# A change to a kernel

A Trainium2 kernel in raw Bass. Each change is traced through the code before it is run; then its result is given, and at the end why.

## The inputs

From the reference program:

~~~python
kernel_name = 'mk_conv_seq_d1_conv_nhwc192_r2_188ace'
~~~

The reference program's inputs, by name, type and shape:

~~~text
x: float32 [8, 64, 64, 96]
L0_conv_u_w: float32 [288, 96]
L0_conv_u_b: float32 [288]
L0_conv_v_w: float32 [288, 96]
L0_conv_v_b: float32 [288]
L0_conv_o_w: float32 [96, 288]
L0_conv_o_b: float32 [96]
L0_conv_rpe1_pos_w: float32 [256, 1]
L0_conv_rpe1_pos_b: float32 [256]
L0_conv_rpe1_lw: float32 [3, 256, 256]
L0_conv_rpe1_lb: float32 [3, 256]
L0_conv_rpe1_out_w: float32 [288, 256]
L0_conv_rpe1_out_b: float32 [288]
L0_conv_rpe2_pos_w: float32 [256, 1]
L0_conv_rpe2_pos_b: float32 [256]
L0_conv_rpe2_lw: float32 [3, 256, 256]
L0_conv_rpe2_lb: float32 [3, 256]
L0_conv_rpe2_out_w: float32 [288, 256]
L0_conv_rpe2_out_b: float32 [288]
~~~

## The kernel

This version passes the check below.

~~~python
import itertools
import concourse.bass as bass
from concourse import mybir
from contextlib import ExitStack
IMAGES, HEIGHT, WIDTH, E = 8, 64, 64, 96
D = 288
RPE, LAYERS = 256, 3
EPS = 1e-8
P = 128
H = P // 2
NB = 4
STEPS = HEIGHT // 2
HALVES = IMAGES // NB
ALL_STEPS = HALVES * STEPS
KE = E + 1
NCH = D // E
UNIT = 8
UNITS = D // UNIT
RC = RPE // P
TOK = NB * P
CH = 4
CHUNKS = STEPS // CH
PAIRS = 4
NORM_STEPS = 2
STAGES = 3
YSETS = 3
EARLY = 256
ROOT_GUESS = 0x1FBD1DF5
def tno_kernel(nc, x, x_eT, u_wT, u_b, v_wT, v_b, o_wT, o_b, pos_w, pos_b, lwT, lb, out_wT, out_b, out):
    f32, f32r, i32 = mybir.dt.float32, mybir.dt.float32r, mybir.dt.int32
    ALU, ACT, AX = mybir.AluOpType, mybir.ActivationFunctionType, mybir.AxisListType
    ctx = ExitStack()
    with ctx:
        base = -(-nc.sbuf_base // 32) * 32
        def place(name, shape, offset, dtype=f32):
            return nc.alloc_sbuf_tensor_at(name, shape, dtype, offset=base + offset)
        V_BYTES = STEPS * D * NB * 4
        v = place("v", [P, STEPS * NB, D], 0)
        w_raw = place("w_raw", [KE, 2, D], 0)
        x_all = place("x_all", [P, STEPS, NB, E], V_BYTES - STEPS * NB * E * 4)
        R0 = 79104
        r_lw = place("r_lw", [P, 2, LAYERS, RC, RPE], R0)
        r_ow = place("r_ow", [P, 2, RC, D], R0 + 12288)
        r_ob = place("r_ob", [1, 2, D], R0 + 16896)
        V = V_BYTES
        U_BYTES = D * NB * 4
        u_in = place("u_in", [P, CH, NB, D], V)
        x_e = place("x_e", [E, 2, TOK], V + 18432)
        x_e1 = place("x_e1", [E, CH, TOK], V + 18432)
        XHL = [22528, 28160]
        xh = [place(f"xh{k}", [KE, TOK], V + XHL[k], f32r) for k in range(2)]
        xl = [place(f"xl{k}", [KE, TOK], V + XHL[k] + 2048, f32r) for k in range(2)]
        xa = [place(f"xa{k}", [P, NB, E], V + (26624, 32256)[k]) for k in range(2)]
        u_out = place("u_out", [P, NB, D], V + 33792)
        g = place("g", [KE, 2, NCH, TOK], V + 38400, f32r)
        g1 = [place(f"g1{k}", [KE, 2, NCH, TOK], V + 26624 + 12288 * k, f32r) for k in range(2)]
        stage = [place(f"stage{k}", [P, 2, H, UNIT], V + (9216, 46592, 13824)[k]) for k in range(STAGES)]
        toepA = [place(f"toepA{k}", [P, UNIT, H], V + (50688, 28160)[k]) for k in range(2)]
        vt = [place(f"vt{k}", [P, UNIT, P], V + 38400 + 4096 * k) for k in range(2)]
        r_diag = place("r_diag", [P, 2, P], V + 33792)
        r_pos = place("r_pos", [P, P], V + 34816)
        r_ones = place("r_ones", [P, P], V + 35328)
        r_posi = place("r_posi", [P, P], V + 35840, i32)
        r_h = place("r_h", [P, 2, RC, P], V + 38400)
        r_sq = place("r_sq", [P, 2, RC, P], V + 40448)
        r_in = place("r_in", [P, 2, RC, P], V + 42496)
        x_sq = place("x_sq", [P, CH * NB, E], V + 44544)
        r_a = place("r_a", [P, 2, D], V + 50688)
        r_pw = place("r_pw", [P, 2, 2, RC], V + 52992)
        r_lb = place("r_lb", [P, 2, LAYERS, RC], V + 53024)
        K = V + 53120
        wv = place("wv", [KE, 2, D], K, f32r)
        wu = place("wu", [KE, 2, D], K + 2304, f32r)
        wo = place("wo", [KE, 2, NCH, E], K + 4608, f32r)
        ident = place("ident", [P, P], K + 6912)
        swap = place("swap", [P, P], K + 7424)
        rn = place("rn", [P, ALL_STEPS * NB], K + 7936)
        x_n = place("x_n", [P, NORM_STEPS * NB, E], K + 8960)
        wo_raw = place("wo_raw", [KE, NCH, E], K + 8960)
        n_tmp = place("n_tmp", [P, 3, CH * NB + 2], K + 12032)
        assert base + K + 12256 <= nc.sbuf_usable_end
        ps = ctx.enter_context(nc.psum_tensor("ps", [P, 8, 512], f32))
        X_BANK, O_BANK, Y_BANK = 6, 7, 4
        VT_BANK = 4
        SET_BANK = [0, 2, 6]
        u_dram = nc.dram_tensor("u_dram", (HALVES, STEPS, P, D * NB), f32, kind="Internal").ap()
        a_dram = nc.dram_tensor("a_dram", (2, UNITS, P, UNIT), f32, kind="Internal").ap()
        def sem(name):
            return ctx.enter_context(nc.semaphore(name))
        x_all_loaded = sem("x_all_loaded")
        weights_loaded, wo_loaded, wo_split = sem("weights_loaded"), sem("wo_loaded"), sem("wo_split")
        w_split = sem("w_split")
        pos_loaded, rpe_loaded = sem("pos_loaded"), sem("rpe_loaded")
        zeroed, consts_ready, positions = sem("zeroed"), sem("consts_ready"), sem("positions")
        dve_chain, norm_chain = sem("dve_chain"), sem("norm_chain")
        rpe_squared, rpe_summed, rpe_diag = sem("rpe_squared"), sem("rpe_summed"), sem("rpe_diag")
        rpe_spread, rpe_normed, rpe_layer = sem("rpe_spread"), sem("rpe_normed"), sem("rpe_layer")
        a_ready, a_stored = sem("a_ready"), sem("a_stored")
        xn_loaded, squared, norms_summed, norms_ready = (
            sem("xn_loaded"), sem("squared"), sem("norms_summed"), sem("norms_ready"))
        xa_loaded = [sem(f"xa_loaded{k}") for k in range(2)]
        x_scaled, x_transposed, xh_ready, xl_ready = (
            sem("x_scaled"), sem("x_transposed"), sem("xh_ready"), sem("xl_ready"))
        projected, silu_done = sem("projected"), sem("silu_done")
        rows_set, g_rows_set = sem("rows_set"), sem("g_rows_set")
        ua_stored = [sem(f"ua_stored{k}") for k in range(2)]
        ub_stored = sem("ub_stored")
        u_loaded = [sem(f"u_loaded{k}") for k in range(CH)]
        ug_part, ug_ready, y_transposed = sem("ug_part"), sem("ug_ready"), sem("y_transposed")
        gh_ready, gl_ready = sem("gh_ready"), sem("gl_ready")
        o_projected, o_ready = sem("o_projected"), sem("o_ready")
        xe_loaded = [[sem(f"xe_loaded{h}{k}") for k in range((2, CH)[h])] for h in range(2)]
        o_stored = [[sem(f"o_stored{h}{k}") for k in range((2, CH)[h])] for h in range(2)]
        stage_loaded = [sem(f"stage_loaded{k}") for k in range(STAGES)]
        toepA_ready = sem("toepA_ready")
        vt_transposed, vt_ready = sem("vt_transposed"), sem("vt_ready")
        a_done, rows_half, conv_done = sem("a_done"), sem("rows_half"), sem("conv_done")
        y_nat, y_cross = sem("y_nat"), sem("y_cross")
        def wait(engine, semaphore, count):
            if isinstance(count, int) and count <= 0:
                return
            engine.wait_ge(semaphore, count)
        def chunks(engine, body, alone=1, after=None, tail=2):
            for c in range(alone):
                body(c, c == 0, False)
            if after:
                after()
            with engine.Fori(alone, CHUNKS - tail) as c:
                body(c, False, False)
            for c in range(CHUNKS - tail, CHUNKS):
                body(c, False, c == CHUNKS - 1)
        def conv_through(engine, half, unit):
            engine.wait_ge(y_nat, UNITS * half + unit + 1)
            engine.wait_ge(y_cross, 2 * (UNITS * half + unit + 1))
        block = ctx.enter_context(nc.Block())
        @block.sync
        def _(sp):
            def rows_of(half, step, steps, i):
                j, first = step // (STEPS // 2), STEPS * half + 2 * (step % (STEPS // 2))
                return x[first:first + 2 * steps].rearrange("s (q c) (j i e) -> j i c (s q) e", q=2, j=2, i=2)[j, i]
            def tokens_of(array, half, step):
                j, first = step // (STEPS // 2), STEPS * half + 2 * (step % (STEPS // 2))
                return array[first:first + 2].rearrange("s e (j m) -> j e s m", j=2)[j]
            def load_x_all(c):
                wait(sp, x_all_loaded, 32 * c)
                for i in range(2):
                    sp.dma_start(x_all[H * i:H * i + H, CH * c:CH * (c + 1)].rearrange("p s n e -> p (s n) e"),
                                 rows_of(0, CH * c, CH, i)).then_inc(x_all_loaded, 16)
            load_x_all(0)
            sp.dma_start(r_pw[:, 0], pos_w).then_inc(pos_loaded, 16)
            sp.dma_start(r_pw[:, 1], pos_b).then_inc(pos_loaded, 16)
            sp.dma_start(w_raw[0:E, 0], v_wT).then_inc(weights_loaded, 16)
            sp.dma_start(w_raw[E:KE, 0], v_b).then_inc(weights_loaded, 16)
            sp.dma_start(w_raw[0:E, 1], u_wT).then_inc(weights_loaded, 16)
            sp.dma_start(w_raw[E:KE, 1], u_b).then_inc(weights_loaded, 16)
            load_x_all(1)
            sp.dma_start(r_lb[:], lb).then_inc(rpe_loaded, 16)
            for n in range(2):
                sp.dma_start(r_lw[:, n], lwT[n].rearrange("l (c p) o -> p l c o", p=P)).then_inc(rpe_loaded, 16)
                sp.dma_start(r_ow[:, n], out_wT[n].rearrange("(c p) o -> p c o", p=P)).then_inc(rpe_loaded, 16)
                sp.dma_start(r_ob[0:1, n], out_b[n:n + 1, :]).then_inc(rpe_loaded, 16)
            for c in range(2, CHUNKS):
                load_x_all(c)
            sp.dma_start(wo_raw[0:E], o_wT.rearrange("(k c) e -> c k e", c=E)).then_inc(wo_loaded, 16)
            sp.dma_start(wo_raw[E:KE, 0], o_b).then_inc(wo_loaded, 16)
            def store_a():
                sp.wait_ge(a_ready, 2)
                for n in range(2):
                    sp.dma_start(a_dram[n].rearrange("u k c -> k u c"),
                                 r_a[:, n].rearrange("p (u c) -> p u c", c=UNIT)).then_inc(a_stored, 16)
            def load_norms(j):
                wait(sp, norms_summed, CHUNKS + j)
                for i in range(2):
                    sp.dma_start(x_n[H * i:H * i + H], rows_of(1, NORM_STEPS * j, NORM_STEPS, i)).then_inc(xn_loaded, 16)
            def load_xa(t, r):
                for i in range(2):
                    sp.dma_start(xa[r % 2][H * i:H * i + H], rows_of(1, t, 1, i)).then_inc(xa_loaded[r % 2], 16)
            def load_u(half, t, r):
                sp.dma_start(u_in[:, r % CH].rearrange("p n c -> p (n c)"),
                             u_dram[half, bass.ds(t, 1)].rearrange("s p m -> p (s m)")).then_inc(u_loaded[r % CH], 16)
            def store_u(half, t, source, stored):
                sp.wait_ge(silu_done, PAIRS * (STEPS * half + t) + PAIRS)
                sp.dma_start(u_dram[half, bass.ds(t, 1)].rearrange("s p m -> p (s m)"),
                             source.rearrange("p n c -> p (n c)")).then_inc(stored, 16)
            def load_xe(half, t, r):
                k = r % (2, CH)[half]
                sp.dma_start((x_e, x_e1)[half][:, k].rearrange("e (s m) -> e s m", s=2), tokens_of(x_eT, half, t)
                             ).then_inc(xe_loaded[half][k], 16)
            def store_out(half, t, r):
                k = r % (2, CH)[half]
                sp.wait_ge(o_ready, STEPS * half + t + 1)
                sp.dma_start(tokens_of(out, half, t), (x_e, x_e1)[half][:, k].rearrange("e (s m) -> e s m", s=2)
                             ).then_inc(o_stored[half][k], 16)
            def load_stage(half, n):
                k = n % STAGES
                if n >= STAGES:
                    sp.wait_ge(toepA_ready, UNITS * half + n - STAGES + 1)
                    sp.wait_ge(conv_done, 2 * (UNITS * half + n - STAGES + 1))
                src = a_dram[0, n]
                runs = bass.AP(src.tensor, src.offset, [[UNIT, H], [UNITS * P * UNIT, 2], [1, H * UNIT]])
                for i in range(2):
                    sp.dma_start(stage[k][H * i:H * i + H].rearrange("p a k c -> p a (k c)"), runs
                                 ).then_inc(stage_loaded[k], 16)
            def after_networks():
                store_a()
                sp.wait_ge(a_stored, 32)
                load_stage(0, 0)
            def phase_a(c, first, last):
                for r in range(CH):
                    store_u(0, CH * c + r, u_in[:, r % 2], ua_stored[r % 2])
            for c in range(CHUNKS):
                if c == LAYERS + 1:
                    after_networks()
                phase_a(c, c == 0, c == CHUNKS - 1)
            def phase_c(half):
                extra = {}
                if half == 0:
                    sp.wait_ge(norms_summed, CHUNKS)
                    load_stage(0, 1)
                    load_stage(0, 2)
                    sp.wait_ge(wo_split, 4)
                    load_norms(0)
                    extra[12] = lambda: load_norms(1)
                    extra[24] = lambda: load_norms(2)
                else:
                    sp.wait_ge(y_transposed, NCH * STEPS)
                    load_stage(1, 2)
                    sp.wait_ge(o_projected, STEPS)
                    load_stage(1, 1)
                for n in range(STAGES, UNITS):
                    load_stage(half, n)
                    if n in extra:
                        extra[n]()
                    if n == 4:
                        for k in range(2):
                            if half == 0:
                                sp.wait_ge(ua_stored[k], 16 * (STEPS // 2))
                            else:
                                sp.wait_ge(ub_stored, 16 * STEPS)
                            load_u(half, k, k)
                    if n == 6:
                        if half:
                            for k in range(2):
                                sp.wait_ge(o_stored[0][k], 16 * (STEPS // 2))
                        else:
                            load_xa(0, 0)
                        for k in range((2, CH)[half]):
                            load_xe(half, k, k)
                if half == 0:
                    load_xa(1, 1)
                sp.wait_ge(toepA_ready, UNITS * half + UNITS)
                sp.wait_ge(conv_done, 2 * UNITS * (half + 1) - 4)
                load_u(half, 2, 2)
                sp.wait_ge(conv_done, 2 * UNITS * (half + 1))
                load_u(half, 3, 3)
            def phase_b0():
                def body(c, first, last):
                    for r in range(CH):
                        t = CH * c + r
                        if not (first and r == 0) and not (last and r > 0):
                            sp.wait_ge(y_transposed, NCH * t)
                            load_u(0, t + 3, r + 3)
                        if not (last and r >= CH - 2):
                            sp.wait_ge(x_transposed, STEPS + t + 1)
                            load_xa(t + 2, r)
                        if not first or r >= 2:
                            sp.wait_ge(o_stored[0][r % 2], 32 * c + 16 * (r // 2))
                            load_xe(0, t, r)
                        if not (first and r == 0):
                            store_out(0, t - 1, r + 1)
                        if r % 2 and not (isinstance(c, int) and 2 * c + r // 2 + 3 >= CHUNKS * 2):
                            load_norms(2 * c + (r // 2 + 3))
                        store_u(1, t, u_out, ub_stored)
                for c in range(CHUNKS):
                    body(c, c == 0, c == CHUNKS - 1)
                sp.wait_ge(y_transposed, NCH * (STEPS - 1))
                load_stage(1, 0)
                store_out(0, STEPS - 1, STEPS - 1)
            def phase_b1():
                def body(c, first, last):
                    for r in range(CH):
                        t = CH * c + r
                        if not (first and r == 0) and not (last and r > 0):
                            sp.wait_ge(y_transposed, NCH * STEPS + NCH * t)
                            load_u(1, t + 3, r + 3)
                        if not (first and r < CH - 1) and not (last and r == CH - 1):
                            up = (r + 1) // CH
                            sp.wait_ge(o_stored[1][(r + 1) % CH], 16 * c + 16 * up)
                            load_xe(1, t + 1, r + 1)
                        if not first or r >= 2:
                            store_out(1, t - 2, r + 2)
                for c in range(CHUNKS):
                    body(c, c == 0, c == CHUNKS - 1)
                for t in range(STEPS - 2, STEPS):
                    store_out(1, t, t)
            phase_c(0)
            phase_b0()
            phase_c(1)
            phase_b1()
            for k in range(2):
                sp.wait_ge(o_stored[0][k], 16 * (STEPS // 2))
            for k in range(CH):
                sp.wait_ge(o_stored[1][k], 16 * (STEPS // CH))
        @block.gpsimd
        def _(pool):
            nc.gpsimd.memset(ident[:], 0.0).then_inc(zeroed, 1)
            nc.gpsimd.memset(r_ones[:], 1.0).then_inc(zeroed, 1)
            pool.wait_ge(zeroed, 2)
            nc.gpsimd.affine_select(out=ident[:], in_=ident[:], compare_op=ALU.not_equal, fill=1.0, base=0,
                                    pattern=[[-1, P]], channel_multiplier=1).then_inc(consts_ready, 1)
            nc.gpsimd.iota(r_posi[:], pattern=[[-1, P]], base=WIDTH - 1, channel_multiplier=0).then_inc(positions, 1)
            pool.wait_ge(positions, 1)
            nc.gpsimd.tensor_copy(r_pos[:], r_posi[:]).then_inc(positions, 1)
            def scale(xs, source, r):
                factor = rn[:, bass.ds(xs * NB, NB)].unsqueeze(2).to_broadcast([P, NB, E])
                nc.gpsimd.tensor_tensor(out=xa[r % 2][:], in0=source, in1=factor, op=ALU.mult).then_inc(x_scaled, 1)
            def scale_a0(t, c, r):
                pool.wait_ge(norms_ready, c + 1)
                wait(pool, x_transposed, t - 1)
                scale(t, x_all[:, bass.ds(t, 1)].rearrange("p s n e -> p (s n) e"), r)
            def scale_a1(t, loads, pair, r):
                pool.wait_ge(norms_ready, CHUNKS + pair + 1)
                pool.wait_ge(xa_loaded[r % 2], 32 * loads)
                scale(STEPS + t, xa[r % 2][:], r)
            def square(source, target):
                nc.gpsimd.tensor_tensor(out=target, in0=source, in1=source, op=ALU.mult).then_inc(squared, 1)
            def square_a0(c, r):
                if r == 0:
                    pool.wait_ge(x_all_loaded, 32 * (c + 1))
                    wait(pool, norms_summed, c)
                square(x_all[:, bass.ds(CH * c + r, 1)].rearrange("p s n e -> p (s n) e"),
                       x_sq[:, NB * r:NB * (r + 1)])
            def square_a1(j):
                pool.wait_ge(xn_loaded, 32 * (j + 1))
                square(x_n[:], x_n[:])
            for r in range(2):
                square_a0(0, r)
            for r in range(CH - 2):
                square_a0(1, r)
            def phase_a(c, first, last):
                for r in range(CH):
                    scale_a0(CH * c + r, c, r)
                    if first and r == 0:
                        for k in range(2):
                            nc.gpsimd.tensor_copy(swap[:, H * k:H * k + H], ident[:, H - H * k:P - H * k]
                                                  ).then_inc(consts_ready, 1)
                        square_a0(1, CH - 2)
                        square_a0(1, CH - 1)
                    if not (isinstance(c, int) and c >= CHUNKS - 2):
                        for k in ((), (0,), (1,), (2, 3))[r]:
                            square_a0(c + 2, k)
            chunks(pool, phase_a)
            for j in range(3):
                square_a1(j)
            scale_a1(0, 1, 0, 0)
            def gate(half, t, r, loads, start=0, end=D):
                pool.wait_ge(u_loaded[r % CH], 16 * CHUNKS * half + 16 * loads)
                tile = u_in[:, r % CH, :, start:end]
                return nc.gpsimd.tensor_tensor(
                    out=tile, in0=tile, in1=v[:, bass.ds(t * NB, NB), start:end], op=ALU.mult)
            def open_b(half):
                conv_through(pool, half, EARLY // UNIT - 1)
                gate(half, 0, 0, 1, 0, EARLY).then_inc(ug_part, 1)
                conv_through(pool, half, UNITS - 1)
                pool.wait_ge(ug_part, half + 1)
                gate(half, 0, 0, 1, EARLY, D).then_inc(ug_ready, 1)
            open_b(0)
            scale_a1(1, 1, 0, 1)
            def body0(c, first, last):
                for r in range(CH):
                    t = CH * c + r
                    if not (last and r == CH - 1):
                        gate(0, t + 1, r + 1, c + 1 + (r + 1) // CH).then_inc(ug_ready, 1)
                    if not (last and r >= CH - 2):
                        scale_a1(t + 2, 2 * c + (r // 2 + 2), 2 * c + (r // 2 + 1), r)
                    if r % 2 and not (isinstance(c, int) and 2 * c + r // 2 + 3 >= 2 * CHUNKS):
                        square_a1(2 * c + (r // 2 + 3))
            chunks(pool, body0)
            open_b(1)
            def body1(c, first, last):
                for r in range(CH):
                    if not (last and r == CH - 1):
                        gate(1, CH * c + (r + 1), r + 1, c + 1 + (r + 1) // CH).then_inc(ug_ready, 1)
            chunks(pool, body1)
        @block.scalar
        def _(act):
            def high_x(xs, r, bank=X_BANK):
                act.wait_ge(x_transposed, xs + 1)
                wait(act, projected, PAIRS * (xs - 1))
                nc.scalar.copy(xh[r % 2][0:E], ps[0:E, bank]).then_inc(xh_ready, 1)
            def silu(xs, pair, target):
                act.wait_ge(projected, PAIRS * xs + (pair + 1))
                b = 2 * (pair % 2)
                nc.scalar.activation(target, ps[:, b:b + 2, 0:D], ACT.Silu).then_inc(silu_done, 1)
            def silu_v(half, t, pair):
                if half:
                    act.wait_ge(ug_ready, t + 1)
                silu(STEPS * half + t, pair, v[:, bass.ds(t * NB + 2 * pair, 2)])
            def silu_u(half, t, pair, tile, stored, count):
                wait(act, stored, count)
                silu(STEPS * half + t, 2 + pair, tile[:, 2 * pair:2 * pair + 2])
            def high_g(m, k, bank, tile, free):
                act.wait_ge(y_transposed, NCH * m + (k + 1))
                wait(act, o_projected, free)
                nc.scalar.copy(tile[0:E, 0, k], ps[0:E, bank]).then_inc(gh_ready, 1)
            high_x(0, 0)
            def phase_a(c, first, last):
                for r in range(CH):
                    t = CH * c + r
                    if not (last and r == CH - 1):
                        high_x(t + 1, r + 1)
                    for pair in range(2):
                        silu_v(0, t, pair)
                    for pair in range(2):
                        silu_u(0, t, pair, u_in[:, r % 2], ua_stored[r % 2], 32 * c + 16 * (r // 2))
            chunks(act, phase_a)
            def phase_c(half):
                def evacuate_vt(n):
                    N = UNITS * half + n
                    act.wait_ge(vt_transposed, N + 1)
                    wait(act, conv_done, 2 * (N - 1))
                    nc.scalar.copy(vt[n % 2][:], ps[:, VT_BANK:VT_BANK + 2].rearrange("p b (c m) -> p (b c) m", m=P)
                                   ).then_inc(vt_ready, 1)
                def evacuate_y(n):
                    act.wait_ge(conv_done, 2 * (UNITS * half + n + 1))
                    nc.scalar.copy(v[:, :, UNIT * n:UNIT * n + NB],
                                   ps[:, SET_BANK[n % YSETS]].rearrange("p (c m) -> p m c", m=P)).then_inc(y_nat, 1)
                evacuate_vt(0)
                evacuate_vt(1)
                for n in range(UNITS):
                    evacuate_y(n)
                    if n + 2 < UNITS:
                        evacuate_vt(n + 2)
                    elif n + 2 == UNITS and half == 0:
                        high_x(STEPS, 0, VT_BANK)
            def body0(c, first, last):
                for r in range(CH):
                    t = CH * c + r
                    start = first and r == 0
                    if not start and not (last and r == CH - 1):
                        high_x(STEPS + t + 1, r + 1)
                    banks = [Y_BANK + (NCH * r + k) % 2 for k in range(NCH)]
                    if start:
                        for pair in range(2):
                            silu_v(1, t, pair)
                    for k in range(2):
                        high_g(t, k, banks[k], g, t)
                    if not start:
                        for pair in range(2):
                            silu_v(1, t, pair)
                    high_g(t, 2, banks[2], g, t)
                    for pair in range(2):
                        silu_u(1, t, pair, u_out, ub_stored, 16 * t)
                    if start:
                        high_x(STEPS + 1, 1)
            def body1(c, first, last):
                for r in range(CH):
                    t = CH * c + r
                    for k in range(NCH):
                        high_g(STEPS + t, k, NCH * (r % 2) + k, g1[r % 2], 0 if first and r < 2 else STEPS + t - 1)
            phase_c(0)
            chunks(act, body0)
            phase_c(1)
            chunks(act, body1)
        @block.vector
        def _(dve):
            links = [0]
            def link(instruction):
                links[0] += 1
                instruction.then_inc(dve_chain, 1)
                dve.wait_ge(dve_chain, links[0])
            def inverse(total, root, inv):
                ts, stt = nc.vector.tensor_scalar, nc.vector.scalar_tensor_tensor
                steps = [lambda: ts(root.bitcast(i32), total.bitcast(i32), 1, None, ALU.logical_shift_right),
                         lambda: ts(root.bitcast(i32), root.bitcast(i32), float(ROOT_GUESS), None, ALU.add)]
                for _ in range(3):
                    steps += [lambda: nc.vector.reciprocal(inv, root),
                              lambda: stt(out=inv, in0=inv, scalar=0.5, in1=total, op0=ALU.mult, op1=ALU.mult),
                              lambda: stt(out=root, in0=root, scalar=0.5, in1=inv, op0=ALU.mult, op1=ALU.add)]
                return steps + [lambda: ts(root, root, EPS, None, ALU.add)]
            for k in range(2):
                nc.vector.memset(xh[k][E:KE].bitcast(f32), 1.0).then_inc(rows_set, 1)
                nc.vector.memset(xl[k][E:KE].bitcast(f32), 0.0).then_inc(rows_set, 1)
            dve.wait_ge(x_all_loaded, 32)
            for r in (2, 3):
                nc.vector.tensor_tensor(out=x_sq[:, NB * r:NB * (r + 1)], in0=x_all[:, r], in1=x_all[:, r],
                                        op=ALU.mult).then_inc(squared, 1)
            dve.wait_ge(pos_loaded, 2 * 16)
            dve.wait_ge(positions, 2)
            for n in range(2):
                for c in range(RC):
                    last = nc.vector.tensor_scalar(r_h[:, n, c], r_pos[:], r_pw[:, 0, n, c:c + 1],
                                                   r_pw[:, 1, n, c:c + 1], ALU.mult, ALU.add)
            link(last)
            def norms(first_step, steps, batch, layer=None):
                cols = steps * NB
                wide = cols if layer is None else cols + 2
                total, root, inv = (n_tmp[:, k, 0:wide] for k in range(3))
                small = [lambda: nc.vector.tensor_scalar(total[:, 0:cols], total[:, 0:cols], 1.0 / E, None, ALU.mult)]
                small += inverse(total, root, inv)
                small += [lambda: nc.vector.reciprocal(rn[:, bass.ds(first_step * NB, cols)], root[:, 0:cols])]
                links = len(small) - 1
                def piece(k):
                    if k == 0:
                        dve.wait_ge(norms_summed, batch + 1)
                        if layer is not None:
                            dve.wait_ge(rpe_summed, layer + 1)
                            nc.vector.tensor_scalar(total[:, cols:wide], ps[:, 7, 0:2 * P:P], 1.0 / RPE, None, ALU.mult)
                    else:
                        dve.wait_ge(norm_chain, links * batch + k)
                    small[k]().then_inc(norm_chain if k < links else norms_ready, 1)
                    if k == links and layer is not None:
                        link(nc.vector.reciprocal(inv[:, cols:wide], root[:, cols:wide]))
                        for n in range(2):
                            nc.vector.tensor_scalar(r_diag[:, n], ident[:], inv[:, cols + n:cols + n + 1], None,
                                                    ALU.mult).then_inc(rpe_diag, 1)
                return [lambda k=k: piece(k) for k in range(len(small))]
            def sum_squares(steps, x2, batch, squares):
                dve.wait_ge(squared, squares)
                nc.vector.reduce_sum(n_tmp[:, 0, 0:steps * NB], x2, axis=AX.X).then_inc(norms_summed, 1)
            def sum_a0(c):
                sum_squares(CH, x_sq[:], c, CH * (c + 1))
            def sum_a1(j):
                sum_squares(NORM_STEPS, x_n[:], CHUNKS + j, CH * CHUNKS + j + 1)
            def norms_a0(c, layer=None):
                return norms(CH * c, CH, c, layer)
            def norms_a1(j):
                return norms(STEPS + NORM_STEPS * j, NORM_STEPS, CHUNKS + j)
            def run(pieces):
                for piece in pieces:
                    piece()
            def rpe_square():
                nc.vector.tensor_tensor(out=r_sq[:], in0=r_h[:], in1=r_h[:], op=ALU.mult).then_inc(rpe_squared, 1)
            def rpe_norm(layer):
                dve.wait_ge(rpe_spread, layer + 1)
                for c in range(RC):
                    nc.vector.scalar_tensor_tensor(out=r_in[:, :, c], in0=r_h[:, :, c], scalar=0.0,
                                                   in1=ps[:, 4, 0:2 * P].rearrange("p (n k) -> p n k", n=2),
                                                   op0=ALU.max, op1=ALU.mult).then_inc(rpe_normed, 1)
            def rpe_finish(layer):
                if layer == 0:
                    dve.wait_ge(rpe_loaded, 7 * 16)
                dve.wait_ge(rpe_layer, layer + 1)
                for n in range(2):
                    if layer == LAYERS:
                        nc.vector.tensor_copy(r_a[:, n], ps[:, 4 + n, 0:D]).then_inc(a_ready, 1)
                    else:
                        for c in range(RC):
                            last = nc.vector.tensor_scalar(
                                r_h[:, n, c], ps[:, 5, (RC * n + c) * P:(RC * n + c + 1) * P],
                                r_lb[:, n, layer, c:c + 1], None, ALU.add)
                if layer < LAYERS:
                    link(last)
                    rpe_square()
            def low_x(xs, r, bank=X_BANK):
                dve.wait_ge(xh_ready, xs + 1)
                nc.vector.tensor_tensor(out=xl[r % 2][0:E], in0=ps[0:E, bank], in1=xh[r % 2][0:E].bitcast(f32),
                                        op=ALU.subtract).then_inc(xl_ready, 1)
            sum_a0(0)
            run(norms_a0(0))
            rpe_square()
            dve.wait_ge(weights_loaded, 4 * 16)
            for n, w in enumerate((wv, wu)):
                nc.vector.tensor_copy(w[:, 0], w_raw[:, n]).then_inc(w_split, 1)
                dve.wait_ge(w_split, 2 * n + 1)
                nc.vector.tensor_tensor(out=w[:, 1], in0=w_raw[:, n], in1=w[:, 0].bitcast(f32), op=ALU.subtract
                                        ).then_inc(w_split, 1)
            low_x(0, 0)
            def phase_a(c, first, last):
                networks = isinstance(c, int) and c <= LAYERS
                for r in range(CH):
                    if not (last and r == CH - 1):
                        low_x(CH * c + (r + 1), r + 1)
                    if r == 0 and not last:
                        pieces = norms_a0(c + 1, c if networks else None)
                    if r < 2 and not last:
                        half_way = len(pieces) // 2
                        run(pieces[half_way * r:half_way * (r + 1)])
                    if networks and r == 2:
                        rpe_norm(c)
                    if networks and r == 3:
                        rpe_finish(c)
                    if r == 3 and not (isinstance(c, int) and c >= CHUNKS - 2):
                        sum_a0(c + 2)
            sum_a0(1)
            chunks(dve, phase_a, LAYERS + 1)
            dve.wait_ge(wo_loaded, 2 * 16)
            for n, (w, raw) in enumerate(((wo[0:E], wo_raw[0:E]), (wo[E:KE, :, 0:1], wo_raw[E:KE, 0:1]))):
                nc.vector.tensor_copy(w[:, 0], raw).then_inc(wo_split, 1)
                dve.wait_ge(wo_split, 2 * n + 1)
                nc.vector.tensor_tensor(out=w[:, 1], in0=raw, in1=w[:, 0].bitcast(f32), op=ALU.subtract).then_inc(wo_split, 1)
            def phase_c(half):
                def toeplitz(n):
                    dve.wait_ge(stage_loaded[n % STAGES], 32 * ((UNITS // STAGES) * half + n // STAGES + 1))
                    nc.vector.tensor_copy(toepA[n % 2][:], stage[n % STAGES][:, 0].rearrange("p k c -> p c k")[:, :, ::-1]
                                          ).then_inc(toepA_ready, 1)
                def evacuate_crossed(n):
                    for k in range(2):
                        to, of = slice(H * k, H * k + H), slice(H - H * k, P - H * k)
                        nc.vector.tensor_copy(
                            v[to, :, UNIT * n + NB:UNIT * n + UNIT],
                            ps[of, SET_BANK[n % YSETS] + 1].rearrange("p (c m) -> p m c", m=P)
                        ).then_inc(y_cross, 1)
                toeplitz(0)
                if half:
                    add_x(0, STEPS - 1, STEPS - 1, 16 * (STEPS // 2))
                dve.wait_ge(projected, PAIRS * STEPS * (half + 1))
                toeplitz(1)
                for n in range(UNITS):
                    if n + 2 < UNITS:
                        dve.wait_ge(a_done, 2 * (UNITS * half + n + 1))
                        toeplitz(n + 2)
                    dve.wait_ge(conv_done, 2 * (UNITS * half + n + 1))
                    evacuate_crossed(n)
                    if half == 0 and n in (6, 16):
                        sum_a1((n - 6) // 10)
                        run(norms_a1((n - 6) // 10))
                    if half == 0 and n == UNITS - 2:
                        low_x(STEPS, 0, VT_BANK)
            def set_rows(half, tiles):
                dve.wait_ge(conv_done, 2 * UNITS * (half + 1))
                for tile in tiles:
                    for k, value in enumerate((1.0, 0.0)):
                        nc.vector.memset(tile[E:KE, k, 0].bitcast(f32), value).then_inc(g_rows_set, 1)
            def low_g(m, k, bank, tile):
                dve.wait_ge(gh_ready, NCH * m + (k + 1))
                nc.vector.tensor_tensor(out=tile[0:E, 1, k], in0=ps[0:E, bank], in1=tile[0:E, 0, k].bitcast(f32),
                                        op=ALU.subtract).then_inc(gl_ready, 1)
            def add_x(half, t, r, loads):
                k = r % (2, CH)[half]
                tile = (x_e, x_e1)[half][:, k]
                dve.wait_ge(xe_loaded[half][k], loads)
                dve.wait_ge(o_projected, STEPS * half + t + 1)
                bank = O_BANK if half == 0 else 6 + r % 2
                nc.vector.tensor_tensor(out=tile, in0=ps[0:E, bank], in1=tile, op=ALU.add).then_inc(o_ready, 1)
            def body0(c, first, last):
                for r in range(CH):
                    t = CH * c + r
                    start = first and r == 0
                    if not start and not (last and r == CH - 1):
                        low_x(STEPS + t + 1, r + 1)
                    banks = [Y_BANK + (NCH * r + k) % 2 for k in range(NCH)]
                    between = iter(())
                    if r % 2 == 0 and not last:
                        j = 2 * c + (r // 2 + 2)
                        sum_a1(j)
                        between = iter(norms_a1(j))
                    low_g(t, 0, banks[0], g)
                    run(itertools.islice(between, 2))
                    low_g(t, 1, banks[1], g)
                    if not start:
                        add_x(0, t - 1, r + 1, 32 * c + 16 * ((r - 1) // 2) + 16)
                    run(itertools.islice(between, 6))
                    low_g(t, 2, banks[2], g)
                    run(between)
                    if start:
                        low_x(STEPS + 1, 1)
            def body1(c, first, last):
                for r in range(CH):
                    t = CH * c + r
                    if not first or r >= 2:
                        add_x(1, t - 2, r + 2, 16 * c + (16 if r >= 2 else 0))
                    for k in range(NCH):
                        low_g(STEPS + t, k, NCH * (r % 2) + k, g1[r % 2])
            phase_c(0)
            set_rows(0, [g])
            for tile, value in ((xh[1], 1.0), (xl[1], 0.0)):
                nc.vector.memset(tile[E:KE].bitcast(f32), value).then_inc(rows_set, 1)
            chunks(dve, body0)
            phase_c(1)
            set_rows(1, g1)
            chunks(dve, body1)
            for t in range(STEPS - 2, STEPS):
                add_x(1, t, t, 16 * CHUNKS)
        @block.tensor
        def _(pe):
            def rpe_part(layer, r):
                if r == 0:
                    if layer == 0:
                        pe.wait_ge(rpe_loaded, 7 * 16)
                        pe.wait_ge(zeroed, 2)
                    pe.wait_ge(rpe_squared, layer + 1)
                    for n in range(2):
                        for c in range(RC):
                            last = nc.tensor.matmul(ps[:, 7, n * P:(n + 1) * P], r_sq[:, n, c], r_ones[:],
                                                    start=(c == 0), stop=(c == RC - 1))
                    last.then_inc(rpe_summed, 1)
                elif r == 2:
                    pe.wait_ge(rpe_diag, 2 * (layer + 1))
                    for n in range(2):
                        last = nc.tensor.matmul(ps[:, 4, n * P:(n + 1) * P], r_ones[:], r_diag[:, n],
                                                start=True, stop=True)
                    last.then_inc(rpe_spread, 1)
                elif r == 3:
                    pe.wait_ge(rpe_normed, RC * (layer + 1))
                    for n in range(2):
                        if layer < LAYERS:
                            for o in range(RC):
                                for c in range(RC):
                                    last = nc.tensor.matmul(ps[:, 5, (RC * n + o) * P:(RC * n + o + 1) * P],
                                                            r_lw[:, n, layer, c, o * P:(o + 1) * P], r_in[:, n, c],
                                                            start=(c == 0), stop=(c == RC - 1))
                        else:
                            for c in range(RC):
                                nc.tensor.matmul(ps[:, 4 + n, 0:D], r_in[:, n, c], r_ow[:, n, c],
                                                 start=(c == 0), stop=False)
                            last = nc.tensor.matmul(ps[:, 4 + n, 0:D], r_ones[0:1], r_ob[0:1, n], start=False, stop=True)
                    last.then_inc(rpe_layer, 1)
            SPLIT = ((0, 0), (1, 0), (0, 1))
            def transpose_x(xs, r, bank=X_BANK):
                pe.wait_ge(x_scaled, xs + 1)
                wait(pe, xl_ready, xs)
                for n in range(NB):
                    last = nc.tensor.transpose(ps[0:E, bank, n * P:(n + 1) * P], xa[r % 2][:, n], ident[:])
                last.then_inc(x_transposed, 1)
            def project(xs, r, pair):
                pe.wait_ge(xl_ready, xs + 1)
                wait(pe, silu_done, PAIRS * xs + (pair - 1))
                w = (wv, wu)[pair // 2]
                for n in range(2 * (pair % 2), 2 * (pair % 2) + 2):
                    for k, (xp, wp) in enumerate(SPLIT):
                        last = nc.tensor.matmul(ps[:, n, 0:D], (xh, xl)[xp][r % 2][:, n * P:(n + 1) * P],
                                                w[:, wp], start=(k == 0), stop=(k == len(SPLIT) - 1))
                last.then_inc(projected, 1)
            def transpose_g(half, t, r, k, bank, free):
                m = STEPS * half + t
                pe.wait_ge(ug_ready, m + 1)
                wait(pe, gl_ready, free)
                columns = ps[0:E, bank].rearrange("p (s i q c) -> p s q i c", s=2, i=2, q=2)
                for n in range(NB):
                    last = nc.tensor.transpose(columns[:, n // 2, n % 2], u_in[:, r % CH, n, k * E:(k + 1) * E], ident[:])
                last.then_inc(y_transposed, 1)
            def project_out(m, tile, bank, free, which=range(NCH)):
                for k in which:
                    if k == 0:
                        wait(pe, o_ready, free)
                    pe.wait_ge(gl_ready, NCH * m + (k + 1))
                    rows = KE if k == 0 else E
                    for s, (gp, wp) in enumerate(SPLIT):
                        last = nc.tensor.matmul(ps[0:E, bank], wo[0:rows, wp, k], tile[0:rows, gp, k],
                                                start=(k + s == 0), stop=(k == NCH - 1 and s == len(SPLIT) - 1))
                    if k == NCH - 1:
                        last.then_inc(o_projected, 1)
            pe.wait_ge(consts_ready, 1)
            transpose_x(0, 0)
            pe.wait_ge(rows_set, 4)
            pe.wait_ge(w_split, 4)
            def phase_a(c, first, last):
                for r in range(CH):
                    t = CH * c + r
                    if not (last and r == CH - 1):
                        transpose_x(t + 1, r + 1)
                    if isinstance(c, int) and c <= LAYERS:
                        rpe_part(c, r)
                    for pair in range(PAIRS):
                        project(t, r, pair)
            chunks(pe, phase_a, LAYERS + 1)
            def phase_c(half):
                def transpose_v(n):
                    N = UNITS * half + n
                    wait(pe, vt_ready, N)
                    for c in range(UNIT):
                        last = nc.tensor.transpose(
                            ps[:, VT_BANK + c // NB, (c % NB) * P:(c % NB + 1) * P],
                            v[:, :, UNIT * n + c],
                            (ident, swap)[c // NB][:])
                    last.then_inc(vt_transposed, 1)
                def along_columns(n):
                    N = UNITS * half + n
                    pe.wait_ge(toepA_ready, N + 1)
                    if n >= YSETS:
                        conv_through(pe, half, n - YSETS)
                    bank = SET_BANK[n % YSETS]
                    for c in range(NB):
                        for k, h, b in ((0, 0, 0), (1, 1, 0), (0, 1, 1), (1, 0, 1)):
                            of, to, ch = slice(H * k, H * k + H), slice(H * h, H * h + H), NB * b + c
                            last = nc.tensor.matmul(ps[to, bank + b, c * P:(c + 1) * P], toepA[n % 2][of, ch],
                                                    v[of, :, UNIT * n + ch],
                                                    start=(c == 0), stop=False, skip_group_check=True)
                            if c == NB - 1 and b:
                                last.then_inc(a_done, 1)
                def along_rows(n, part):
                    N = UNITS * half + n
                    if part == 0:
                        pe.wait_ge(vt_ready, N + 1)
                        pe.wait_ge(stage_loaded[n % STAGES], 32 * ((UNITS // STAGES) * half + n // STAGES + 1))
                    else:
                        pe.wait_ge(rows_half, 2 * (N + 1))
                    bank = SET_BANK[n % YSETS]
                    for c in range(NB):
                        for j in range(2):
                            rows, b = slice(H * j, H * j + H), (j + part) % 2
                            ch = NB * b + c
                            last = nc.tensor.matmul(ps[:, bank + b, c * P + H * j:c * P + H * j + H],
                                                    vt[n % 2][rows, ch], stage[n % STAGES][rows, 1, :, ch][:, ::-1],
                                                    start=False, stop=True, skip_group_check=True)
                            if c == NB - 1:
                                last.then_inc((rows_half, conv_done)[part], 1)
                pe.wait_ge(silu_done, PAIRS * STEPS * (half + 1) - 2)
                transpose_v(0)
                for n in range(UNITS):
                    if n == 0:
                        pe.wait_ge(silu_done, PAIRS * STEPS * (half + 1) - 1)
                    elif n == 1:
                        pe.wait_ge(silu_done, PAIRS * STEPS * (half + 1))
                    elif n == 2:
                        wait(pe, o_ready, STEPS * half)
                    along_columns(n)
                    if n:
                        along_rows(n - 1, 1)
                    if n + 1 < UNITS:
                        transpose_v(n + 1)
                    elif half == 0:
                        pe.wait_ge(vt_ready, UNITS)
                        transpose_x(STEPS, 0, VT_BANK)
                    along_rows(n, 0)
                along_rows(UNITS - 1, 1)
            def body0(c, first, last):
                for r in range(CH):
                    t = CH * c + r
                    xs = STEPS + t
                    start = first and r == 0
                    banks = [Y_BANK + (NCH * r + k) % 2 for k in range(NCH)]
                    if start:
                        conv_through(pe, 0, UNITS - 2)
                        for pair in range(2):
                            project(xs, r, pair)
                        conv_through(pe, 0, UNITS - 1)
                    elif not (last and r == CH - 1):
                        transpose_x(xs + 1, r + 1)
                    for k in range(2):
                        transpose_g(0, t, r, k, banks[k], 0 if start else NCH * t + (k - 1))
                    if not start:
                        if first and r == 1:
                            pe.wait_ge(rows_set, 6)
                        for pair in range(2):
                            project(xs, r, pair)
                    transpose_g(0, t, r, 2, banks[2], NCH * t + 1)
                    project(xs, r, 2)
                    if start:
                        pe.wait_ge(g_rows_set, 2)
                    project_out(t, g, O_BANK, t, range(2))
                    project(xs, r, 3)
                    project_out(t, g, O_BANK, t, (2,))
                    if start:
                        transpose_x(xs + 1, 1)
            def body1(c, first, last):
                for r in range(CH):
                    t = CH * c + r
                    if first and r == 0:
                        conv_through(pe, 1, UNITS - 1)
                    for k in range(NCH):
                        transpose_g(1, t, r, k, NCH * (r % 2) + k, 0 if first and r < 2 else NCH * (STEPS - 2) + NCH * t + (k + 1))
                    if first and r == 1:
                        pe.wait_ge(g_rows_set, 6)
                    if not (first and r == 0):
                        project_out(STEPS + t - 1, g1[(r + 1) % 2], 6 + (r + 1) % 2, 0 if first and r < 3 else STEPS + t - 2)
            phase_c(0)
            chunks(pe, body0)
            phase_c(1)
            chunks(pe, body1)
            project_out(ALL_STEPS - 1, g1[1], 7, ALL_STEPS - 2)
def kernel(**inputs):
    import numpy as _np
    import concourse.bacc as _bacc
    from concourse import mybir as _mybir
    from concourse.bass_utils import run_bass_kernel_spmd as _run
    get = {k.replace("L0_conv_", ""): _np.asarray(a) for k, a in inputs.items()}
    both = lambda name: _np.stack([get["rpe1_" + name], get["rpe2_" + name]])
    x = get["x"].reshape(HALVES, NB, STEPS, 2, WIDTH, E).transpose(0, 2, 3, 4, 1, 5)
    arrays = {
        "x": x.reshape(ALL_STEPS, P, NB * E),
        "x_eT": x.transpose(0, 1, 5, 4, 2, 3).reshape(ALL_STEPS, E, TOK),
        "u_wT": get["u_w"].T, "u_b": get["u_b"].reshape(1, D),
        "v_wT": get["v_w"].T, "v_b": get["v_b"].reshape(1, D),
        "o_wT": get["o_w"].T, "o_b": get["o_b"].reshape(1, E),
        "pos_w": both("pos_w").reshape(2, RC, P).transpose(2, 0, 1),
        "pos_b": both("pos_b").reshape(2, RC, P).transpose(2, 0, 1),
        "lwT": both("lw").transpose(0, 1, 3, 2), "lb": both("lb").reshape(2, LAYERS, RC, P).transpose(3, 0, 1, 2),
        "out_wT": both("out_w").transpose(0, 2, 1), "out_b": both("out_b"),
    }
    nc = _bacc.Bacc("TRN2", target_bir_lowering=False, num_devices=1)
    ins, args = {}, []
    for name, a in arrays.items():
        a = _np.ascontiguousarray(a)
        ins[f"in_{name}"] = a
        args.append(nc.dram_tensor(f"in_{name}", a.shape, _mybir.dt.from_np(a.dtype), kind="ExternalInput").ap())
    args.append(nc.dram_tensor("out_0", (ALL_STEPS, E, TOK), _mybir.dt.float32, kind="ExternalOutput").ap())
    tno_kernel(nc, *args)
    r = _run(nc, [ins], core_ids=[0])
    y = _np.asarray(r.results[0]["out_0"]).reshape(HALVES, STEPS, E, NB, 2, WIDTH)
    return _np.ascontiguousarray(y.transpose(0, 3, 1, 4, 5, 2)).reshape(IMAGES, HEIGHT, WIDTH, E)
~~~

## The check

Each version is built for the chip and then run in the instruction-level simulator with its race detector on. The run must end, and the outputs must be finite and agree with the reference within bounds. A version can fail by a data race, a semaphore race, a deadlock, NaN or inf, wrong values, a read of memory that it has not written, or a refusal by the build. The simulator fills memory that was never written with NaN and refuses most reads of bytes that still belong to an earlier tile.

## Change 1, to the kernel above

~~~diff
--- before.py
+++ after.py
@@ -159,8 +159,7 @@
                 sp.dma_start(r_lw[:, n], lwT[n].rearrange("l (c p) o -> p l c o", p=P)).then_inc(rpe_loaded, 16)
                 sp.dma_start(r_ow[:, n], out_wT[n].rearrange("(c p) o -> p c o", p=P)).then_inc(rpe_loaded, 16)
                 sp.dma_start(r_ob[0:1, n], out_b[n:n + 1, :]).then_inc(rpe_loaded, 16)
-            for c in range(2, CHUNKS):
-                load_x_all(c)
+            load_x_all(2)
             sp.dma_start(wo_raw[0:E], o_wT.rearrange("(k c) e -> c k e", c=E)).then_inc(wo_loaded, 16)
             sp.dma_start(wo_raw[E:KE, 0], o_b).then_inc(wo_loaded, 16)
             def store_a():
@@ -206,6 +205,8 @@
                 sp.wait_ge(a_stored, 32)
                 load_stage(0, 0)
             def phase_a(c, first, last):
+                if c + 3 < CHUNKS:
+                    load_x_all(c + 3)
                 for r in range(CH):
                     store_u(0, CH * c + r, u_in[:, r % 2], ua_stored[r % 2])
             for c in range(CHUNKS):
@@ -260,15 +261,15 @@
                         if not (first and r == 0) and not (last and r > 0):
                             sp.wait_ge(y_transposed, NCH * t)
                             load_u(0, t + 3, r + 3)
-                        if not (last and r >= CH - 2):
-                            sp.wait_ge(x_transposed, STEPS + t + 1)
-                            load_xa(t + 2, r)
+                        if t + 3 < STEPS:
+                            sp.wait_ge(x_transposed, STEPS + t + 2)
+                            load_xa(t + 3, r + 1)
                         if not first or r >= 2:
                             sp.wait_ge(o_stored[0][r % 2], 32 * c + 16 * (r // 2))
                             load_xe(0, t, r)
                         if not (first and r == 0):
                             store_out(0, t - 1, r + 1)
-                        if r % 2 and not (isinstance(c, int) and 2 * c + r // 2 + 3 >= CHUNKS * 2):
+                        if r % 2 == 0 and 2 * c + r // 2 + 3 < CHUNKS * 2:
                             load_norms(2 * c + (r // 2 + 3))
                         store_u(1, t, u_out, ub_stored)
                 for c in range(CHUNKS):
@@ -641,16 +642,15 @@
                         low_x(STEPS + t + 1, r + 1)
                     banks = [Y_BANK + (NCH * r + k) % 2 for k in range(NCH)]
                     between = iter(())
+                    low_g(t, 0, banks[0], g)
+                    low_g(t, 1, banks[1], g)
+                    if not start:
+                        add_x(0, t - 1, r + 1, 32 * c + 16 * ((r - 1) // 2) + 16)
                     if r % 2 == 0 and not last:
                         j = 2 * c + (r // 2 + 2)
                         sum_a1(j)
                         between = iter(norms_a1(j))
-                    low_g(t, 0, banks[0], g)
-                    run(itertools.islice(between, 2))
-                    low_g(t, 1, banks[1], g)
-                    if not start:
-                        add_x(0, t - 1, r + 1, 32 * c + 16 * ((r - 1) // 2) + 16)
-                    run(itertools.islice(between, 6))
+                    run(itertools.islice(between, 4))
                     low_g(t, 2, banks[2], g)
                     run(between)
                     if start:
~~~

### Trace

1. The hunks, in order.
- Preamble of `sync`: the loop issuing `load_x_all(2..7)` becomes `load_x_all(2)` alone. It touches `x_all` and `x_all_loaded`.
- `sync` `phase_a`: it gains `load_x_all(c + 3)` for `c + 3 < 8`, placed before the four `store_u` calls.
- `sync` `phase_b0`: `load_xa(t + 2, r)` behind `x_transposed >= STEPS+t+1` becomes `load_xa(t + 3, r + 1)` behind `STEPS+t+2`, for `t + 3 < STEPS`. It touches `xa[0]`, `xa[1]` and `xa_loaded`.
- Same body: `load_norms(2c + r//2 + 3)` moves from odd r to even r. It touches `x_n` and `xn_loaded`.
- `vector` `body0`: `sum_a1`/`norms_a1` move behind two `low_g` calls and `add_x`, and the split becomes 4 plus the rest.

2. Constants: STEPS = 32, CHUNKS = 8, CH = 4, UNITS = 36, PAIRS = 4, NCH = 3.

3. Is every chunk of `x_all` still loaded? The preamble loads 0, 1 and 2; `phase_a` trips c = 0..4 load 3..7. All eight are present, once each. Each load waits `x_all_loaded >= 32*c`, so two chunks never have increments in flight together, and the pool wait `32 * (c + 1)` still identifies its chunk.

4. Can the later issue stall phase A? In trip c the pool squares chunk c+2, which `sync` issues at the head of trip c-1. That needs only the stores of trip c-2. The tightest place is c = 4, where `after_networks` waits `a_ready >= 2` before `load_x_all(7)`. `a_ready` comes from `rpe_finish(3)` in vector trip 3, whose `sum_a0(5)` needs chunk 5, issued in `sync` trip 2. Chunk 6 is issued in trip 3, ahead of that wait. Chunk 7 is wanted by the pool in trip 5. No cycle forms.

5. Does v overwrite an `x_all` chunk that lands late? v step t ends at 4608(t+1); `x_all` step t ends at 98304+1536(t+1). The first stays at or below the second up to t = 31, so silu of step t touches only `x_all` steps up to t. Those were loaded, scaled and transposed before `projected` let the silu run. The memory side of this hunk is ordered.

6. The `xa` prefetch. The initial loads in `phase_c(0)` are unchanged: `load_xa(0, 0)` at n = 6 and, after the loop, `load_xa(1, 1)`. The new body runs t = 0..28 and loads steps 3..31. By hand:
- t = 0 (r = 0): wait `x_transposed >= 34`, load step 3 into `xa[1]`.
- t = 1: wait `x_transposed >= 35`, load step 4 into `xa[0]`.
- t = 13 (r = 1): wait 47, load step 16 into `xa[0]`.
- t = 28: wait 62, load step 31 into `xa[1]`.
Which line loads step 2? The old one did at t = 0 through `load_xa(t + 2, r)`. In the new code no line does.

7. What does the consumer of step 2 wait for? In pool `body0` at t = 0, the call `scale_a1(t + 2, 2 * c + (r // 2 + 2), ...)` is `scale_a1(2, 2, 1, 0)`, which runs `pool.wait_ge(xa_loaded[0], 64)`. The only earlier load into `xa[0]` is step 0, with two DMAs of 16 each, giving 32. The next one that increments `xa_loaded[0]` is step 4, at `sync` t = 1.

8. Could step 4 stand in for it and give wrong values instead? `sync` must first pass `x_transposed >= STEPS + 1 + 2 = 35`. The count is one per x step, 35 being reached when xs = 34 has been transposed. `transpose_x(34, ...)` waits `x_scaled >= 35`, and that increment is issued by `scale_a1(2, ...)`, which is held on `xa_loaded[0] >= 64`. So `sync` waits for the tensor engine, the tensor engine for the pool, and the pool for `sync`. The cycle has no other supplier.

9. Is that point reached? At t = 0, `x_transposed >= 34` needs xs = 33 transposed, which the tensor engine does at the end of its start step. Step 1 is in `xa[1]`, and `scale_a1(1, ...)` waits `xa_loaded[1] >= 32`, which is met. The work before it needs `low_g(0, 0..2)`. The vector engine now does k = 0 and 1, then `sum_a1(2)`, needing `squared >= 35` from `square_a1(2)`, itself needing `xn_loaded >= 96`. `load_norms(0..2)` were issued in `phase_c(0)`. So `low_g` k = 2 runs, `project_out` completes, and xs = 33 is transposed.

10. The rest of `sync` t = 0: `load_norms(3)` waits `norms_summed >= 11`, given by `sum_a1(2)`. `store_u(1, 0)` waits `silu_done >= 132`, given by the fourth silu of that step. Neither blocks. At t = 1, `y_transposed >= 3` is met, then the wait for 35 never is.

11. The norms placement: `load_norms(j)` for j = 3..15 is issued once each at even t = 0..24, and `norms_summed >= CHUNKS + j` means the previous `x_n` contents were summed. `square_a1(3)` runs in the pool at t = 1, after its t = 0 scale, so it cannot release the cycle.

12. The vector split: the pieces keep their order and their `norm_chain` waits. `run(between)` finishes them in the same r, before the next `sum_a1` rewrites `n_tmp`. For t = 0 the `rn` columns of pair 1 and later become ready without needing step 2. Nothing here supplies `xa_loaded[0]`.

13. Weighing: the `x_all` change, the norms move and the vector reordering hold as traced. The `xa` prefetch was deepened by one step without a load of step 2, and this gives a certain wait cycle in the second trip of phase B0, independent of timing. Step 4 cannot slip in early, since its own gate depends on step 2. The forecast is a hang: `sync`, `tensor` and `gpsimd` wait on each other for ever.

Verdict before the run: it deadlocks (chance of passing: 2 in 100).

### Result

The version deadlocked.

~~~text
DeadlockException: Deadlock detected!
simulate(): machine quiescent with 10 timeline(s) still parked — deadlock:
  Core 0: PL waits for SP, SP waits for PE, PE waits for PL.
  The program has branches, so an instruction said to be still to come may never run.
  Core 0: PL is stuck at I-1286 (TensorTensor, kernel.py:317): xa_loaded0 (Sem124) is 32 and must be >= 64. SP I-379 (DMACopy, kernel.py:176) would add 16, but SP is stuck at it; 27 more instructions would add to it.
  Core 0: SP is stuck at I-379 (DMACopy, kernel.py:176): x_transposed (Sem127) is 34 and must be >= 35. PE I-7572 (Matmult, kernel.py:714) would add 1, but comes 4 instructions after I-7568, where PE is stuck; 13 more instructions would add to it.
  Core 0: PE is stuck at I-7568 (EventSemaphore, just before kernel.py:714): x_scaled (Sem126) is 34 and must be >= 35. PL I-1286 (TensorTensor, kernel.py:317) would add 1, but PL is stuck at it; 13 more instructions would add to it.
  Core 0: DVE is stuck at I-3729 (TensorTensor, kernel.py:558): xh_ready (Sem128) is 34 and must be >= 35. ACT I-2092 (TensorCopy, kernel.py:391) would add 1, but comes 1 instruction after I-2091, where ACT is stuck; 13 more instructions 
~~~

## Trying a fix

Steps 6 to 8 found this fault. PL at kernel.py:317 needs xa_loaded0 at 64 for step 2 and has 32; SP I-379 is step 4's load, needing x_transposed 35; PE needs x_scaled 35. The repair must load step 2 before the loop, once x_transposed reaches 33.

~~~diff
--- before.py
+++ after.py
@@ -256,4 +256,6 @@
                 load_u(half, 3, 3)
             def phase_b0():
+                sp.wait_ge(x_transposed, STEPS + 1)
+                load_xa(2, 0)
                 def body(c, first, last):
                     for r in range(CH):
~~~

The load brings xa_loaded[0] to 64, so step 2 is scaled and transposed and step 4 may follow. The wait for 33 protects step 0 in xa[0]; its transpose precedes the last conv_done that phase_c(0) awaits, so the wait adds no cycle. Later loads keep their parity and counts. The remaining risk is a fault in the moved norms or later prefetches, which the deadlock hid; their waits recount without a cycle. Chance of passing: 90 in 100.

The patched version passed the check.

The pass confirms that step 2's load was the missing supplier and shows no second fault; the patched version was not run on a chip. It cures the fault and gives up neither an overlap nor a part of the change. "The repair must load step 2 before the loop" is too strict: `body` at t = 0 would do as well. The wait for 33 is not needed either, because the last `conv_done` wait of `phase_c(0)` already comes after that transpose. The moved norms were not tested alone.

## Why change 1 failed

The rule comes from the code's own counts: prologue and loop together have to load every step. Before the change `load_xa(t + 2, r)` started at step 2, right where `phase_c(0)` ended. The Trainium skill's page on debugging hangs names an unsatisfiable set of semaphore waits as a usual cause, so a chip would likely hang too (not run).

The trace in hindsight. The forecast was right. Step 6 decided it by finding that no line loads step 2; steps 7 and 8 turned that into the ring. Two statements are wrong, though neither bears on the verdict. Step 12 says that the `rn` columns of "pair 1 and later" need nothing from step 2. That holds for pairs 1 and 2 only, because `square_a1(3)` stands in the pool behind the stuck scale, as step 11 says. Step 13 puts the cycle in the second trip of phase B0, but `sync` and `tensor` stop in the second step (t = 1) of the first trip, c = 0. The result bears out step 9, since the run did reach the transpose of the second x step of the half. The patched version keeps every hunk and passed, which supports steps 4, 5, 11 and the vector order in step 12 for the simulator only. No step rested on left-out lines.

To carry over. When the distance of a prefetch inside a loop changes, list every step index loaded by prologue and loop together. If one is missing, compare the consumer's semaphore count with what is issued before the producer's next gate.
